# A change to a kernel

A Trainium2 kernel in raw Bass. Each change is traced through the code before it is run; then its result is given, and at the end why.

## The inputs

From the reference program:

~~~python
kernel_name = 'mk_adaln_d2_jaxref_r8_93f8ba'
~~~

The reference program's inputs, by name, type and shape:

~~~text
L0_attn_x: float32 [8, 512, 128]
L0_attn_Wq: float32 [128, 128]
L0_attn_bq: float32 [128]
L0_attn_Wk: float32 [128, 8]
L0_attn_bk: float32 [8]
L0_attn_Wv: float32 [128, 8]
L0_attn_bv: float32 [8]
L0_attn_Wo: float32 [128, 128]
L0_attn_bo: float32 [128]
L0_ffn_wg: float32 [128, 8]
L0_ffn_w1: float32 [8, 128, 512]
L0_ffn_b1: float32 [8, 512]
L0_ffn_w2: float32 [8, 512, 128]
L0_ffn_b2: float32 [8, 128]
L0_c: float32 [8, 128]
L0_wmod: float32 [128, 768]
L1_attn_qkv_w: float32 [384, 128]
L1_attn_temperature: float32 [16, 1, 1]
L1_attn_proj_w: float32 [128, 128]
L1_attn_proj_b: float32 [128]
L1_ffn_wqkv: float32 [2, 128, 1536]
L1_ffn_q_scale: float32 [2, 64]
L1_ffn_k_scale: float32 [2, 64]
L1_ffn_wo: float32 [2, 512, 128]
L1_ffn_ln_g: float32 [2, 128]
L1_ffn_ln_b: float32 [2, 128]
L1_ffn_w1: float32 [2, 128, 682]
L1_ffn_b1: float32 [2, 682]
L1_ffn_w2: float32 [2, 341, 128]
L1_ffn_b2: float32 [2, 128]
L1_c: float32 [8, 128]
L1_wmod: float32 [128, 768]
~~~

## The kernel

This version passes the check below. Parts that the changes do not touch are left out, as marked.

~~~python
import math
from contextlib import ExitStack, contextmanager
import numpy as np
import concourse.bass as bass
from concourse import mybir
F32 = mybir.dt.float32
BF16 = mybir.dt.bfloat16
I32 = mybir.dt.int32
ALU = mybir.AluOpType
ACT = mybir.ActivationFunctionType
AX = mybir.AxisListType
P = 128
B, N, C = 8, 512, 128
NT = B * N
H, D = 16, 8
UNITS = 4
UH = H // UNITS
CH = N // P
PARTS = 3
TERMS = PARTS * PARTS
RK = TERMS * D
RM = RK + PARTS
VW = 32
# ... lines 24 to 26 left out
PAIRS, HD = 4, 64
INNER = 2 * PAIRS * HD
W = 64
WIN = W + P
HID = C * 4 * 2 // 3
HC = -(-HID // P)
# ... lines 33 to 35 left out
class Program:
    def __init__(self, nc, ctx, ins):
        self.nc, self.ctx, self.ins, self.sems = nc, ctx, ins, {}
# ... lines 39 to 41 left out
    def sb(self, name, shape, dt=F32):
        self.count += 1
        return self.held[-1].enter_context(self.nc.sbuf_tensor(f"{name}_sb{self.count}", shape, dt))
# ... lines 45 to 53 left out
        return self.sems[name]
    def dram(self, name, shape, dt=F32):
        return self.nc.dram_tensor(name, shape, dt, kind="Internal").ap()
def setup(g):
    nc, ins = g.nc, g.ins
    g.bank = [g.ctx.enter_context(nc.psum_tensor(f"bank{i}", [P, 512], F32)) for i in range(8)]
# ... lines 60 to 66 stand in the diff
    cT = g.sb("cT", [P, 2, B])
    sil = g.sb("sil", [P, 2, B])
    tmp = g.sb("mod_tmp", [P, 4, 2 * B])
    wmod = g.sb("wmod", [P, 2, 6 * C])
    ld, prod = g.sem("setup_loaded"), g.sem("mod_products")
    v, ex = g.sem("setup_vector"), g.sem("exp_of_c")
    with nc.Block() as block:
# ... lines 74 to 89 stand in the diff
                    at = 16 * j + 8 * layer
                    mm = pe.matmul(g.bank[0][:, at:at + B], wmod[:, layer, j * C:(j + 1) * C],
                                   sil[:, layer, :], start=(layer + j == 0), stop=True, skip_group_check=True)
            mm.then_inc(prod, 1)
        @block.vector
        def _(dve):
            n = 0
            def step(ins_):
                nonlocal n
# ... lines 99 to 105 stand in the diff
            step(dve.tensor_scalar(sil[:, :, :], sil[:, :, :], 1.0, None, ALU.add))
            step(dve.reciprocal(sil[:, :, :], sil[:, :, :]))
            step(dve.tensor_tensor(sil[:, :, :], sil[:, :, :], cT[:, :, :], ALU.mult))
            dve.wait_ge(prod, 1)
            step(dve.tensor_copy(g.mod[:, :, :], g.bank[0][:, 0:96].rearrange("p (j b) -> p j b", j=6)))
            for j in (1, 4):
                step(dve.tensor_scalar(g.mod[:, j, :], g.mod[:, j, :], 1.0, None, ALU.add))
            for j in (2, 5):
                step(dve.tensor_scalar(tmp[:, 0, :], g.mod[:, j, :], 0.0, 2.0, ALU.is_ge, ALU.mult))
                step(dve.tensor_scalar(tmp[:, 1, :], tmp[:, 0, :], -1.0, None, ALU.add))
# ... lines 116 to 119 left out
def setup_projection(g):
# ... lines 121 to 154 left out
    with nc.Block() as block:
        @block.sync
        def _(sp):
            for dst, src in ((g.wq[:, :, :, :], g.ins["wqkv"]), (g.pcol[:, 0:5], g.ins["pcol"]),
                             (g.rope[:, :, :], g.ins["rope"]), (g.bv[:, :], g.ins["bv"])):
                sp.dma_start(dst, src).then_inc(s["setup"], 16)
# ... lines 161 to 168 left out
        def _(dve):
            dve.wait_ge(s["setup"], 64)
            dve.reciprocal(g.pcol[:, 5:6], g.pcol[:, 4:5]).then_inc(s["setup_dve"], 1)
# ... lines 172 to 179 left out
def norm_load(g, sp, m, slot, x):
    sp.dma_start(g.xn[:, slot, :], x).then_inc(g.ns[f"x_loaded{slot}"], 16)
def norm_mean(g, pe, m, slot):
    s = g.ns
    pe.wait_ge(s[f"x_loaded{slot}"], m * 8 + (16 - 8 * slot))
    pe.wait_ge(s["xc"], m)
    pe.matmul(g.bank[0][:, :], g.mean_w[:, :], g.xn[:, slot, :], start=True, stop=True).then_inc(s["mean"], 1)
def norm_center(g, dve, m, slot):
# ... lines 188 to 191 left out
    dve.tensor_tensor(g.xnc[:, slot, :], g.xn[:, slot, :], g.bank[0][:, :], ALU.subtract).then_inc(s["xc"], 1)
# ... lines 193 to 202 left out
        mm = pe.matmul(g.bank[1][:, c:c + 1], g.sq[:, c * P:(c + 1) * P], g.mean_w[:, 0:1],
                       start=True, stop=True, skip_group_check=True)
    mm.then_inc(s["var"], 1)
def norm_epsilon(g, dve, m):
# ... lines 207 to 209 left out
    dve.tensor_scalar(g.nvar[:, :], g.bank[1][:, 0:CH], LN_EPS, None, ALU.add).then_inc(s["veps"], 1)
def norm_power(g, pool, m):
    s = g.ns
    pool.wait_ge(s["veps"], m + 1)
    pool.wait_ge(s["spread"], m)
    pool.tensor_tensor(g.nrstd[:, :], g.nvar[:, :], g.minus_half[:, 0:CH], ALU.pow).then_inc(s["rstd"], 1)
def norm_repeat(g, dve, m):
# ... lines 217 to 219 left out
    dve.tensor_copy(g.nspread[:, :, :], g.nrstd[:, :].unsqueeze(2).broadcast_to([P, CH, P]))\
       .then_inc(s["spread"], 1)
def norm_spread(g, pe, m):
    s = g.ns
    pe.wait_ge(s["spread"], m + 1)
    for c in range(CH):
        mm = pe.matmul(g.bank[1][:, c * P:(c + 1) * P], g.nspread[:, c, :], g.ident[:, :],
                       start=True, stop=True, skip_group_check=True)
    mm.then_inc(s["rstd_psum"], 1)
def norm_finish(g, dve, m, slot, scale, shift, col, readers):
# ... lines 230 to 236 left out
    at = slice(col, col + 1) if isinstance(col, int) else bass.ds(col, 1)
    dve.tensor_scalar(g.h[:, :], g.xh[:, :], g.mod[:, scale, at], g.mod[:, shift, at], ALU.mult, ALU.add)\
       .then_inc(s["h"], 1)
def project(g, layer, x):
    nc, s = g.nc, g.ps
    lo, hi = B * layer, B * (layer + 1)
    base = B * layer
    def qk_bank(slot, w):
        return g.bank[2 + 2 * slot + w]
    with nc.Block() as block:
        @block.sync
        def _(sp):
# ... lines 249 to 263 left out
            sp.wait_ge(s["parts_stored"], hi * 2 * PARTS * 16)
            sp.wait_ge(s["v_stored"], hi * 17)
        @block.tensor
        def _(pe):
# ... lines 268 to 272 left out
            def batch(it, slot, last):
# ... lines 274 to 292 left out
                for c in range(CH):
                    mm = pe.matmul(g.bank[6][:, c * C:(c + 1) * C], g.h[:, c * P:(c + 1) * P],
                                   g.wq[:, layer, 4 if layer == 0 else 2, :], start=(c == 0), stop=True,
                                   skip_group_check=True)
# ... lines 297 to 323 left out
        def _(act):
# ... lines 325 to 332 left out
            def batch(it, slot, last):
                if layer == 0:
                    norm_ahead(square, it, slot, last)
                for w in range(2):
                    act.wait_ge(s["rot"], it * 2 + w + 1)
                    act.wait_ge(s["parts_stored"], it * 2 * PARTS * 16)
                    act.activation(g.parts[:, w, 0, :], g.qk[:, 2 * slot + w, :], ACT.Copy).then_inc(s["part1"], 1)
# ... lines 340 to 343 left out
                for w in range(2):
                    act.wait_ge(s["res1"], it * 2 + w + 1)
                    act.activation(g.parts[:, w, 1, :], g.res[:, w, :], ACT.Copy).then_inc(s["part2"], 1)
# ... lines 347 to 351 left out
        def _(pool):
# ... lines 353 to 360 left out
            def batch(it, slot, last):
                if layer == 0:
                    norm_ahead(power_norm, it, slot, last)
                for w in range(2):
                    pool.wait_ge(s["part1"], it * 2 + w + 1)
                    pool.wait_ge(s["part3"], it * 2 + 2)
                    pool.tensor_tensor(g.res[:, w, :], g.qk[:, 2 * slot + w, :], g.parts[:, w, 0, :],
                                       ALU.subtract).then_inc(s["res1"], 1)
# ... lines 369 to 372 left out
                for w in range(2):
                    pool.wait_ge(s["part2"], it * 2 + w + 1)
                    pool.tensor_tensor(g.parts[:, w, 2, :], g.res[:, w, :], g.parts[:, w, 1, :],
                                       ALU.subtract).then_inc(s["part3"], 1)
# ... lines 377 to 381 left out
        def _(dve):
            def rotate(it, w, slot):
                dve.wait_ge(s["qk_psum"], it * 4 + 2 * w + 1)
                dve.wait_ge(s["rot"], it * 2)
                dve.scalar_tensor_tensor(out=g.ra[:, w, :], in0=g.bank[2 + 2 * w][:, :],
                                         scalar=g.pcol[:, 2 * w:2 * w + 1], in1=g.rope[:, 0, :],
                                         op0=ALU.add, op1=ALU.mult).then_inc(s["ra"], 1)
                dve.wait_ge(s["qk_psum"], it * 4 + 2 * w + 2)
                dve.scalar_tensor_tensor(out=g.rb[:, w, :], in0=g.bank[3 + 2 * w][:, :],
                                         scalar=g.pcol[:, 2 * w + 1:2 * w + 2], in1=g.rope[:, 1, :],
                                         op0=ALU.add, op1=ALU.mult).then_inc(s["rb"], 1)
# ... lines 393 to 395 left out
                dve.tensor_tensor(g.qk[:, 2 * slot + w, :], g.ra[:, w, :], g.rb[:, w, :], ALU.add).then_inc(s["rot"], 1)
# ... lines 397 to 461 left out
            paired(dve, lo, hi, batch)
def setup_attention(g):
    nc = g.nc
    g.Q = g.sb("Q", [RM, UNITS, UH, N], BF16)
    g.K = g.sb("K", [RM, UNITS, UH, N], BF16)
    g.V = g.sb("V", [P, UNITS, CH, UH * VW])
# ... lines 468 to 488 stand in the diff
    with nc.Block() as block:
        @block.sync
        def _(sp):
            sp.dma_start(g.wo[:, :, :, :], g.ins["wo"]).then_inc(g.as_["setup"], 16)
            sp.dma_start(g.bo[:, :], g.ins["bo"]).then_inc(g.as_["setup"], 16)
# ... lines 494 to 500 stand in the diff
    lo, hi = B * layer, B * (layer + 1)
    per = CH * UH
    scale = float(D) ** -0.5 if causal else 1.0
    SA, SB, OB, MB, YB = g.bank[0:3], g.bank[3:5], g.bank[5], g.bank[6], g.bank[7]
    hk = (lambda h: 0) if causal else (lambda h: h)
    LOADS = 13 * 16
    def first_query(k):
        return P * k if causal else 0
    def batches(engine, batch):
        batch(lo, True, False)
        with engine.Fori(lo + 1, hi - 1) as i:
# ... lines 512 to 517 left out
    with nc.Block() as block:
        @block.sync
        def _(sp):
            def load(i, u):
                it, q = (i, u) if u < UNITS else (i + 1, u - UNITS)
                slot = q
                for part in range(PARTS):
                    src = g.qk_dram[it, 0, q, part].rearrange("d h n -> d (h n)")
                    for t in range(PARTS):
                        r = (PARTS * part + t) * D
                        sp.dma_start(g.Q[r:r + D, slot, :, :].rearrange("d h n -> d (h n)"), src)\
                          .then_inc(g.loaded[slot], 16)
                    src = g.qk_dram[it, 1, q].rearrange("s d h n -> (s d) h n")
                    r = PARTS * part * D
                    if causal:
                        sp.dma_start(g.K[r:r + PARTS * D, slot, 0, :], src[:, 0, :]).then_inc(g.loaded[slot], 16)
                    else:
                        sp.dma_start(g.K[r:r + PARTS * D, slot, :, :], src).then_inc(g.loaded[slot], 16)
# ... lines 536 to 547 stand in the diff
            def batch(i, first, last):
                for q in range(UNITS):
                    if not last or q == 0:
                        if not (first and q == 0):
                            sp.wait_ge(s["pv"], i * 16 + 4 * q)
                        load(i, q + 3)
                    u = m_unit(q, first, last)
                    if u is not None:
                        move_max(i, u)
                    if q == 2:
                        if not first:
                            store(i)
                        sp.dma_start(g.xres[:, :], x[i - lo]).then_inc(s["x_loaded"], 16)
# ... lines 561 to 566 left out
            sp.wait_ge(s["x_stored"], hi * 16)
        @block.tensor
        def _(pe):
            def a_tile(i, u, k, h):
                n = u * per + k * UH + h
                slot, ring = u % UNITS, n % (UNITS * per)
                out = SA[ring % 3]
                width = P * (k + 1) if causal else N
                if k + h == 0:
                    pe.wait_ge(g.loaded[slot], (i + u // UNITS) * LOADS + LOADS)
                if ring >= 3:
                    pe.wait_ge(s["a_max"], i * 64 + n - 2)
                elif ring == 0 and (u or lo):
                    pe.wait_ge(s["a_max"], i * 64 + n)
                mm = pe.matmul(out[:, 0:width], g.Q[0:RK, slot, h, k * P:(k + 1) * P],
                               g.K[0:RK, slot, hk(h), 0:width], start=True, stop=not causal)
                if causal:
# ... lines 584 to 634 stand in the diff
                pe.wait_ge(s["onorm"], i * 4 + q + 1)
                if w == 0:
                    pe.wait_ge(s["ytmp"], i)
                pe.matmul(YB[:, :], g.wo[:, layer, w, :], g.onorm[:, :], start=(w == 0), stop=(w == UNITS - 1),
                          skip_group_check=True).then_inc(s["yacc"], 1)
            def batch(i, first, last):
                for q in range(UNITS):
                    u, m = a_unit(q, last), m_unit(q, first, last)
                    for k in range(CH):
                        for h in range(UH):
# ... lines 645 to 661 stand in the diff
                    for h in range(UH):
                        a_tile(lo, u, k, h)
                turn_max(lo, u)
            batches(pe, batch)
            pv(hi, -1, CH - 1)
            out_project(hi, -2)
            turn_sums(hi, -1, None)
            spread_inverses(hi, -1)
            out_project(hi, -1)
        @block.scalar
        def _(act):
# ... lines 673 to 691 stand in the diff
                act.activation(g.osum[:, :], OB[:, :], ACT.Copy).then_inc(s["o_copied"], 1)
            def batch(i, first, last):
                for q in range(UNITS):
                    m = m_unit(q, first, last)
# ... lines 696 to 729 stand in the diff
                pool.wait_ge(s["x_stored"], (i - 1) * 16)
                pool.tensor_tensor(g.xnew[:, :], g.ytmp[:, :], g.xres[:, :], ALU.add).then_inc(s["xnew"], 1)
            def batch(i, first, last):
                for q in range(UNITS):
# ... lines 734 to 744 stand in the diff
            def maxima(i, u, k, h):
                n = u * per + k * UH + h
# ... lines 747 to 763 stand in the diff
                dve.tensor_tensor(g.onorm[:, :], g.osum[:, :], MB[:, :], ALU.mult).then_inc(s["onorm"], 1)
            def output(i):
                gate = g.mod[:, 2, bass.ds(i - 1, 1)] if not isinstance(i, int) else g.mod[:, 2, i - 1:i]
                dve.wait_ge(s["yacc"], i * 4)
                dve.wait_ge(s["xnew"], i - 1)
                dve.tensor_scalar(g.ytmp[:, :], YB[:, :], g.bo[:, layer:layer + 1], gate, ALU.add, ALU.mult)\
                   .then_inc(s["ytmp"], 1)
            def batch(i, first, last):
                for q in range(UNITS):
                    u = a_unit(q, last)
                    for k in range(CH):
# ... lines 775 to 785 stand in the diff
                    for h in range(UH):
                        maxima(lo, u, k, h)
            batches(dve, batch)
            invert_sums(hi, -1)
            normalise(hi, -1)
            output(hi)
def setup_experts(g):
# ... lines 793 to 795 left out
    g.htok = g.sb("htok", [P, NT // P, C])
# ... lines 797 to 804 left out
    with nc.Block() as block:
        @block.gpsimd
        def _(pool):
            pool.memset(g.htok[:, :, :], 0.0).then_inc(s["zeros"], 1)
        @block.sync
        def _(sp):
            sp.wait_ge(s["zeros"], 1)
# ... lines 812 to 816 left out
def gate(g, x):
    nc, s = g.nc, g.gs
    base = B
    with nc.Block() as block:
        @block.sync
        def _(sp):
# ... lines 823 to 826 left out
            sp.dma_start(g.wg[:, :], g.ins["wg"]).then_inc(s["setup"], 16)
            sp.dma_start(g.route_c[:, :], g.ins["route_c"]).then_inc(s["setup"], 16)
# ... lines 829 to 832 left out
        def _(pe):
# ... lines 834 to 849 left out
            pe.wait_ge(s["setup"], 32)
# ... lines 851 to 885 left out
def route(g):
# ... lines 887 to 895 left out
    base, ones = g.route_c[:, P + E:P + 2 * E], g.ones_w[:, 0:T]
# ... lines 897 to 900 left out
    with nc.Block() as block:
# ... lines 902 to 941 left out
        def _(act):
            act.wait_ge(s["vec"], 2)
            act.activation(ex, big, ACT.Exp).then_inc(s["sq"], 1)
# ... lines 945 to 1050 left out
def combine(g, x1, x2):
    nc, s = g.nc, g.gs
    gathered = [g.sem(f"g_gathered{i}") for i in range(2)]
    with nc.Block() as block:
# ... lines 1055 to 1073 left out
        def _(dve):
            def batch(it, slot, last):
                at, col = slice(it * CH, (it + 1) * CH), slice(it, it + 1)
                if not isinstance(it, int):
                    at, col = bass.ds(it * CH, CH), bass.ds(it, 1)
# ... lines 1079 to 1182 left out
    base = 3 * B
# ... lines 1184 to 1231 left out
def local_layers(g, x_in, x_mid, x_out, x3):
    nc, s = g.nc, g.ls
    lo, hi = 0, 2 * B
    NU, NH, HH = CH * PAIRS, 2 * PAIRS, HD // 2
    S, TB, OB, PB, KB, XB, YB = g.bank[0:2], g.bank[2], g.bank[3], g.bank[4], g.bank[5], g.bank[6], g.bank[7]
    MB = (PB, KB)
# ... lines 1238 to 1256 left out
    with nc.Block() as block:
# ... lines 1258 to 1296 left out
        def _(pe):
# ... lines 1298 to 1334 left out
            def scores(it, n, first):
# ... lines 1336 to 1340 left out
                for e in range(2):
# ... lines 1342 to 1344 left out
                    mm = pe.matmul(out, g.identb[:, :], g.band[:, min(t, 1), :], start=False, stop=True,
                                   skip_group_check=True)
# ... lines 1347 to 1354 left out
            def pv(it, n):
# ... lines 1356 to 1360 left out
                for j in (1, 0) if t else (1,):
                    for e in range(2):
                        at = (2 * p + e) * HD
                        mm = pe.matmul(OB[HD * e:HD * (e + 1), p * P:(p + 1) * P], g.vt[:, t - 1 + j, at:at + HD],
                                       g.pt[:, n % 2, 2 * e + j, :], start=(j == 1), stop=(j == 0 or t == 0),
                                       skip_group_check=True)
                mm.then_inc(s["pv"], 1)
            def chain(it, n, layer):
# ... lines 1369 to 1390 left out
                if 9 <= n < 9 + HC:
                    j = n - 9
                    w, at = min(P, HID - j * P), HID + j * P
# ... lines 1394 to 1397 left out
                if 12 <= n < 12 + HC:
                    j = n - 12
                    w, at = min(P, HID - j * P), j * P
# ... lines 1401 to 1437 left out
        def _(act):
# ... lines 1439 to 1460 left out
            def exps(it, n, first):
# ... lines 1462 to 1464 left out
                for e in range(2):
                    last = act.activation(g.pe_[:, n % 2, e, :], S[n % 2][:, WIN * e:WIN * (e + 1)], ACT.Exp,
                                          bias=g.lnb[:, n % 4, e:e + 1],
                                          scale=g.linv[:, 0, n // PAIRS, 2 * (n % PAIRS) + e:2 * (n % PAIRS) + e + 1],
# ... lines 1469 to 1518 left out
        def _(pool):
# ... lines 1520 to 1528 left out
            def invert_norms(it, a, w):
                pool.wait_ge(s["clip"], it * 2 * CH + 2 * a + w + 1)
                if w == 0:
                    pool.wait_ge(s["exp"], after(it, NU, 4 * (a - 3)))
# ... lines 1533 to 1545 left out
            def normalise(it, n):
                pool.wait_ge(s["exp"], it * NU + n + 1)
                pool.wait_ge(s["turned"], after(it, NU, n - 1))
                pool.wait_ge(s["rsum"], it * NU + n + 1)
# ... lines 1550 to 1552 left out
            def chain(it, n, layer):
                if n == 7:
                    pool.wait_ge(s["veps"], it)
                    pool.wait_ge(s["spread"], it - 1)
# ... lines 1557 to 1577 left out
        def _(dve):
            def rotate(it, a, w, layer):
# ... lines 1580 to 1586 left out
                for lower, upper in ((slice(0, HH), slice(HH, HD)), (slice(HH, HD), slice(0, HH))):
                    dve.tensor_tensor(g.lt2[:, :, lower], psum[:, :, upper],
                                      table(1, lower).broadcast_to([P, NH, HH]), ALU.mult).then_inc(s["t2"], 1)
            def sum_squares(it, a, w):
# ... lines 1591 to 1593 left out
                dve.reduce_sum(g.lss[:, w, :], g.lsq[:, w, :, :], AX.X).then_inc(s["ss"], 1)
# ... lines 1595 to 1605 left out
            def copy_v(it, a):
                dve.wait_ge(s["v_psum"], it * CH + a + 1)
                dve.wait_ge(s["pv"], after(it, NU, 4 * (a - 2)))
# ... lines 1609 to 1617 left out
            def maxima(it, n):
                at = it * NU + n
                dve.wait_ge(s["scores"], at + 1)
                dve.reduce_max(g.lmx[:, n % 4, :], S[n % 2][:, 0:2 * WIN].rearrange("p (e n) -> p e n", e=2),
                               AX.X).then_inc(s["max"], 1)
                dve.wait_ge(s["max"], at + 1)
# ... lines 1624 to 1628 left out
            def inverse_sum(it, n):
                dve.wait_ge(s["exp"], it * NU + n + 1)
                dve.reciprocal(g.lrs[:, n % 4, :], g.lsm[:, n % 4, :]).then_inc(s["rsum"], 1)
            def mlp(it, n, layer):
                if 10 <= n < 10 + HC:
                    j = n - 10
                    w, at = min(P, HID - j * P), 3 + HC + j
# ... lines 1636 to 1639 left out
                if 13 <= n < 13 + HC:
# ... lines 1641 to 1645 left out
                    dve.scalar_tensor_tensor(out=g.hm[0:w, j, :], in0=YB[0:w, :],
                                             scalar=g.lcol[0:w, layer, 3 + j:4 + j], in1=g.gl[0:w, j, :],
                                             op0=ALU.add, op1=ALU.mult).then_inc(s["hidden"], 1)
            def chain(it, n, layer):
                if n == 4:
# ... lines 1651 to 1658 left out
                    dve.tensor_tensor(g.x1l[:, :], g.xr[:, :], YB[:, :], ALU.add).then_inc(s["x1"], 1)
                if n == 5:
                    dve.wait_ge(s["mean"], it)
                    dve.wait_ge(s["xh"], it - 1)
                    dve.tensor_tensor(g.cxc[:, :], g.s2[:, :], YB[:, :], ALU.subtract).then_inc(s["xc"], 1)
                if n == 6:
                    dve.wait_ge(s["var"], it)
                    dve.wait_ge(s["rstd"], it - 1)
                    dve.tensor_scalar(g.cvar[:, :], YB[:, 0:CH], LN_EPS, None, ALU.add).then_inc(s["veps"], 1)
                if n == 7:
                    dve.wait_ge(s["rstd"], it)
                    dve.wait_ge(s["rstd_psum"], it - 1)
                    dve.tensor_copy(g.cspread[:, :, :], g.crs[:, :].unsqueeze(2).broadcast_to([P, CH, P]))\
                       .then_inc(s["spread"], 1)
# ... lines 1673 to 1680 left out
                if n == 15:
# ... lines 1682 to 1684 left out
                    dve.scalar_tensor_tensor(out=x2[:, :], in0=YB[:, :], scalar=col(layer, 2), in1=g.x1l[:, :],
                                             op0=ALU.add, op1=ALU.add).then_inc(s["x2"], 1)
                    if layer == 1:
# ... lines 1688 to 1690 left out
                        dve.scalar_tensor_tensor(out=g.xo[:, :], in0=x2[:, :], scalar=gate, in1=g.xf[:, :],
                                                 op0=ALU.mult, op1=ALU.add).then_inc(s["final"], 1)
# ... lines 1693 to 1712 left out
            for a in range(2):
                for j in range(6 if a == 0 else 4):
                    projections(0, a, j, 0)
            passes(dve, batch, drain)
def build(nc, ins, out):
    with ExitStack() as ctx:
# ... lines 1719 to 1725 stand in the diff
        g.slots_by_expert = g.slots.rearrange("(e s p) c -> e p s c", e=E, p=P)
        g.answers_by_expert = g.answers.rearrange("(e s p) c -> e p s c", e=E, p=P)
        setup(g)
        with g.memory():
            setup_projection(g)
            with g.memory():
                setup_attention(g)
                project(g, 0, ins["xT"])
                attend(g, 0, ins["xT"], x1)
# ... lines 1735 to 1746 left out
        with g.memory():
            setup_local(g)
            local_layers(g, hx, hy, out, x3)
def heads_to_partitions(w):
    lead = w.shape[:-1]
    return np.ascontiguousarray(
# ... lines 1753 to 1761 stand in the diff
    freqs = (1.0 / np.float32(10000.0) ** (np.arange(0, D, 2, dtype=np.float32) / np.float32(D))).astype(np.float32)
    ang = (pos[:, None] * freqs[None, :]).astype(np.float32)
    cos, sin = np.cos(ang).T, np.sin(ang).T
    c8, s8 = np.concatenate([cos, -cos]), np.concatenate([sin, sin])
    rope = np.stack([heads_to_partitions(np.tile(t, (H, 1)).T).T for t in (c8, s8)], 1).astype(np.float32)
    tri = (i[:, None] <= i[None, :]).astype(np.float32)
    e = np.arange(E, dtype=np.float32)
    route_c = np.concatenate([tri, np.tile(np.concatenate([E - e, e * CAP, np.ones(E)]), (P, 1))], 1)
    half = np.arange(0, HD, 2, dtype=np.float32)
    f = 1.0 / np.float32(10000.0) ** (half / np.float32(HD))
    ang = (pos[:, None] * f[None, :]).astype(np.float32)
    ang = np.concatenate([ang, ang], -1)
    power = (pos - N // 2) / np.float32(W // 2)
    xs = ((half + np.float32(0.4 * HD)) / np.float32(1.4 * HD))[None, :] ** power[:, None]
    xs = np.concatenate([xs, xs], -1)
    sign = np.concatenate([-np.ones(HD // 2), np.ones(HD // 2)])
    xs_q = xs * QK_SCALE
    tables = [np.cos(ang) * xs_q, np.sin(ang) * sign * xs_q, np.cos(ang) / xs, np.sin(ang) * sign / xs]
    xpos = np.stack([t.reshape(CH, P, HD).transpose(1, 0, 2) for t in tables], 1).astype(np.float32)
    j = np.arange(WIN)
    seen = (j[None, :] >= i[:, None]) & (j[None, :] <= i[:, None] + W)
# ... lines 1783 to 1789 stand in the diff
    turn = np.r_[D // 2:D, 0:D // 2]
    def turned(w):
        return w.reshape(*w.shape[:-1], H, D)[..., turn].reshape(w.shape)
    def heads(w):
        return np.tile(w, (1,) * (w.ndim - 1) + (H,))
    wq, wk, wv = a["L0_attn_Wq"], heads(a["L0_attn_Wk"]), heads(a["L0_attn_Wv"])
    bq, bk = a["L0_attn_bq"], heads(a["L0_attn_bk"])
    zero = np.zeros((C, C), np.float32)
    w1 = a["L1_attn_qkv_w"].T
    wqkv = np.stack([
        np.stack([h2p(wq), h2p(turned(wq)), h2p(wk), h2p(turned(wk)), wv, zero], 1),
        np.stack([h2p(w1[:, 0:C]), h2p(w1[:, C:2 * C]), w1[:, 2 * C:3 * C], zero, zero, zero], 1)], 1)
# ... lines 1802 to 1808 left out
    def columns(w, n, width=P):
# ... lines 1810 to 1839 left out
def kernel(**inputs):
# ... lines 1841 to 1845 left out
    ins = {k[3:]: nc.dram_tensor(k, v.shape, mybir.dt.from_np(v.dtype), kind="ExternalInput").ap()
# ... lines 1847 to 1851 left out
~~~

## The check

Each version is built for the chip and then run in the instruction-level simulator with its race detector on. The run must end, and the outputs must be finite and agree with the reference within bounds. A version can fail by a data race, a semaphore race, a deadlock, NaN or inf, wrong values, a read of memory that it has not written, or a refusal by the build. The simulator fills memory that was never written with NaN and refuses most reads of bytes that still belong to an earlier tile.

## Change 1, to the kernel above

~~~diff
--- before.py
+++ after.py
@@ -60,7 +60,6 @@
     g.ident = g.sb("ident", [P, P])
     g.identb = g.sb("identb", [P, P], BF16)
     g.mean_w = g.sb("mean_w", [P, P])
-    g.sel_sum = g.sb("sel_sum", [P, UH])
     g.maskf = g.sb("maskf", [P, 2, P])
     g.mask = g.sb("mask", [P, 2, P], BF16)
     g.mod = g.sb("mod", [P, 6, 2 * B])
@@ -74,16 +73,16 @@
         @block.sync
         def _(sp):
             for dst, src in ((g.ident[:, :], ins["ident"]), (g.mean_w[:, :], ins["mean_w"]),
-                             (g.sel_sum[:, :], ins["sel_sum"]), (g.maskf[:, :, :], ins["masks"]),
+                             (g.maskf[:, :, :], ins["masks"]),
                              (cT[:, :, :], ins["cT"]), (wmod[:, :, :], ins["wmod"])):
                 sp.dma_start(dst, src).then_inc(ld, 16)
         @block.scalar
         def _(act):
-            act.wait_ge(ld, 96)
+            act.wait_ge(ld, 80)
             act.activation(sil[:, :, :], cT[:, :, :], ACT.Exp, scale=-1.0).then_inc(ex, 1)
         @block.tensor
         def _(pe):
-            pe.wait_ge(ld, 96)
+            pe.wait_ge(ld, 80)
             pe.wait_ge(v, 5)
             for layer in range(2):
                 for j in range(6):
@@ -99,7 +98,7 @@
                 n += 1
                 ins_.then_inc(v, 1)
                 dve.wait_ge(v, n)
-            dve.wait_ge(ld, 96)
+            dve.wait_ge(ld, 80)
             step(dve.tensor_copy(g.identb[:, :], g.ident[:, :]))
             step(dve.tensor_copy(g.mask[:, :, :], g.maskf[:, :, :]))
             dve.wait_ge(ex, 1)
@@ -468,21 +467,23 @@
     g.wo = g.sb("wo", [P, 2, UNITS, C])
     g.bo = g.sb("bo", [P, 2])
     g.M = g.sb("M", [P, 2, CH, UH])
-    g.mneg = g.sb("mneg", [UH, N])
-    g.mres = g.sb("mres", [UH, N])
-    g.mparts = g.sb("mparts", [UH, PARTS, N], BF16)
-    g.probs = g.sb("probs", [P, 2, UH, N])
+    g.mres = g.sb("mres", [P, CH, UH])
+    g.mcols = g.sb("mcols", [P, CH, UH, PARTS], BF16)
+    g.mrows = g.sb("mrows", [UH * PARTS, N], BF16)
+    g.probs = g.sb("probs", [P, CH, UH, N])
+    g.zero = g.sb("zero", [P, CH * UH * VW])
+    g.seen = g.sb("seen", [P, 1])
     g.osum = g.sb("osum", [P, N])
-    g.rsum = g.sb("rsum", [P, CH * UH])
-    g.rspread = g.sb("rspread", [P, CH * UH, VW])
+    g.rsum = g.sb("rsum", [P, CH, UH])
+    g.rspread = g.sb("rspread", [P, CH, UH, VW])
     g.onorm = g.sb("onorm", [P, N])
     g.xres = g.sb("xres", [P, N])
     g.ytmp = g.sb("ytmp", [P, N])
     g.xnew = g.sb("xnew", [P, N])
     g.as_ = {n: g.sem("a_" + n) for n in (
-        "setup", "a_scores", "a_max", "max_turned", "mneg", "mres", "mpart2", "mpart3", "m_stored",
-        "m_loaded", "b_scores", "exp", "pv", "o_copied", "sums", "rsum", "rspread", "spread", "onorm", "yacc", "x_loaded", "ytmp", "xnew",
-        "x_stored")}
+        "setup", "ones_set", "zero_set", "a_scores", "a_max", "max_turned", "mpart1", "mres", "mpart2", "mpart3", "mrows",
+        "m_loaded", "b_scores", "exp", "masked", "pv", "o_copied", "sums", "rsum", "rspread", "spread", "onorm", "yacc",
+        "x_loaded", "ytmp", "xnew", "x_stored")}
     g.loaded = [g.sem(f"a_loaded{i}") for i in range(UNITS)]
     g.attention_setups += 1
     n_setup = g.attention_setups
@@ -494,7 +495,10 @@
             sp.wait_ge(g.as_["setup"], 32 * n_setup)
         @block.gpsimd
         def _(pool):
-            pool.memset(g.K[64:RM, :, :, :], 1.0)
+            pool.memset(g.K[64:RM, :, :, :], 1.0).then_inc(g.as_["ones_set"], 1)
+            pool.wait_ge(g.as_["ones_set"], n_setup)
+            pool.memset(g.zero[:, :], 0.0).then_inc(g.as_["zero_set"], 1)
+            pool.wait_ge(g.as_["zero_set"], n_setup)
 def attend(g, layer, x, x_out):
     nc, s = g.nc, g.as_
     causal = layer == 0
@@ -536,12 +540,10 @@
                 sp.dma_start(g.V[:, slot, :, :], g.v_dram[it].rearrange(
                     "c p (u m) -> p c u m", u=UNITS)[:, :, q, :]).then_inc(g.loaded[slot], 16)
             def move_max(i, u):
-                at = i * 4 + u
-                sp.wait_ge(s["mpart3"], at + 1)
-                sp.dma_start(g.m_dram, g.mparts[:, :, :]).then_inc(s["m_stored"], 16)
-                sp.wait_ge(s["m_stored"], at * 16 + 16)
-                sp.dma_start(g.Q[RK:RM, u % UNITS, :, :], g.m_dram.rearrange("h s n -> s h n"))\
-                    .then_inc(s["m_loaded"], 16)
+                sp.wait_ge(s["mrows"], i * 4 + u + 1)
+                for h in range(UH):
+                    sp.dma_start(g.Q[RK:RM, u % UNITS, h, :], g.mrows[PARTS * h:PARTS * (h + 1), :])\
+                        .then_inc(s["m_loaded"], 16)
             def store(i):
                 sp.wait_ge(s["xnew"], i)
                 sp.dma_start(x_out[i - lo - 1], g.xnew[:, :]).then_inc(s["x_stored"], 16)
@@ -584,51 +586,51 @@
                     mm = pe.matmul(out[:, width - P:width], g.identb[:, :], g.mask[:, 0, :], start=False, stop=True)
                 mm.then_inc(s["a_scores"], 1)
             def turn_max(i, u):
-                pe.wait_ge(s["a_max"], i * 64 + (u + 1) * per)
-                pe.wait_ge(s["mneg"], 2 * (i * 4 + u))
+                pe.wait_ge(s["mpart3"], i * 4 + u + 1)
+                pe.wait_ge(s["mrows"], i * 4 + u)
                 if u >= 2:
                     pe.wait_ge(s["onorm"], i * 4 + u - 2)
                 for k in range(CH):
-                    mm = pe.transpose(MB[0:UH, k * P:(k + 1) * P], g.M[:, u % 2, k, :], g.ident[:, :])
+                    mm = pe.matmul(MB[0:UH * PARTS, k * P:(k + 1) * P],
+                                   g.mcols[:, k, :, :].rearrange("p h s -> p (h s)"), g.identb[:, :],
+                                   start=True, stop=True, skip_group_check=True)
                 mm.then_inc(s["max_turned"], 1)
             def b_tile(i, q, k, h):
                 n = q * per + k * UH + h
                 t0 = first_query(k)
                 if k + h == 0:
-                    pe.wait_ge(s["m_loaded"], i * 64 + 16 * q + 16)
+                    pe.wait_ge(s["m_loaded"], (i * 4 + q + 1) * 16 * UH)
                 if n >= 2 or not isinstance(i, int) or i:
                     pe.wait_ge(s["exp"], i * 64 + n - 1)
-                mm = pe.matmul(SB[n % 2][:, t0:N], g.K[0:RM, q, hk(h), k * P:(k + 1) * P],
-                               g.Q[0:RM, q, h, t0:N], start=True, stop=not causal)
-                if causal:
-                    mm = pe.matmul(SB[n % 2][:, t0:t0 + P], g.identb[:, :], g.mask[:, 1, :], start=False, stop=True)
-                mm.then_inc(s["b_scores"], 1)
+                pe.matmul(SB[n % 2][:, t0:N], g.K[0:RM, q, hk(h), k * P:(k + 1) * P],
+                          g.Q[0:RM, q, h, t0:N], start=True, stop=True).then_inc(s["b_scores"], 1)
             def pv(i, q, k):
                 t0 = first_query(k)
                 slot = q % UNITS
-                pe.wait_ge(s["exp"], i * 64 + q * per + (k + 1) * UH)
+                if causal:
+                    pe.wait_ge(s["masked"], i * 16 + q * CH + k + 1)
+                else:
+                    pe.wait_ge(s["exp"], i * 64 + q * per + (k + 1) * UH)
                 if k == 0:
                     pe.wait_ge(s["o_copied"], i * 4 + q)
                 for h in range(UH):
                     mm = pe.matmul(OB[VW * h:VW * (h + 1), t0:N], g.V[:, slot, k, VW * h:VW * (h + 1)],
-                                   g.probs[:, k % 2, h, t0:N], start=(k == 0), stop=(k == CH - 1),
+                                   g.probs[:, k, h, t0:N], start=(k == 0), stop=(k == CH - 1),
                                    skip_group_check=True)
                 mm.then_inc(s["pv"], 1)
             def turn_sums(i, q, m):
                 pe.wait_ge(s["o_copied"], i * 4 + q + 1)
                 pe.wait_ge(s["onorm"], i * 4 + q)
                 if m is not None:
-                    pe.wait_ge(s["mneg"], 2 * (i * 4 + m + 1))
+                    pe.wait_ge(s["mrows"], i * 4 + m + 1)
                 for k in range(CH):
-                    mm = pe.matmul(MB[:, UH * k:UH * (k + 1)], g.osum[:, k * P:(k + 1) * P], g.sel_sum[:, :],
-                                   start=True, stop=True, skip_group_check=True)
+                    mm = pe.transpose(MB[:, k * P:(k + 1) * P], g.osum[:, k * P:(k + 1) * P], g.ident[:, :])
                 mm.then_inc(s["sums"], 1)
             def spread_inverses(i, q):
                 pe.wait_ge(s["rspread"], i * 4 + q + 1)
                 for k in range(CH):
-                    mm = pe.matmul(MB[:, k * P:(k + 1) * P],
-                                   g.rspread[:, UH * k:UH * (k + 1), :].rearrange("p h w -> p (h w)"), g.ident[:, :],
-                                   start=True, stop=True, skip_group_check=True)
+                    mm = pe.transpose(MB[:, k * P:(k + 1) * P], g.rspread[:, k, :, :].rearrange("p h w -> p (h w)"),
+                                      g.ident[:, :])
                 mm.then_inc(s["spread"], 1)
             def out_project(i, q):
                 w = q % UNITS
@@ -645,17 +647,17 @@
                             if u is not None:
                                 a_tile(i, u, k, h)
                             b_tile(i, q, k, h)
-                            if (k, h) == (0, 1) and m is not None:
+                            if (k, h) == (1, 3) and m is not None:
                                 turn_max(i, m)
-                            if h == 1 and k:
+                            if h == 3 and k:
                                 pv(i, q, k - 1)
-                            elif h == 1 and not (first and q == 0):
+                            elif h == 3 and not (first and q == 0):
                                 pv(i, q - 1, CH - 1)
-                            if (k, h) == (0, 3) and not (first and q < 2):
+                            if (k, h) == (1, 1) and not (first and q < 2):
                                 out_project(i, q - 2)
-                            if (k, h) == (2, 0) and not (first and q == 0):
+                            if (k, h) == (2, 1) and not (first and q == 0):
                                 turn_sums(i, q - 1, m)
-                            if (k, h) == (2, 3) and not (first and q == 0):
+                            if (k, h) == (3, 1) and not (first and q == 0):
                                 spread_inverses(i, q - 1)
             for u in range(2):
                 for k in range(CH):
@@ -673,19 +675,15 @@
             def exp(i, q, k, h):
                 n = q * per + k * UH + h
                 t0 = first_query(k)
-                if h == 0 and (q * CH + k >= 2 or not isinstance(i, int) or i):
-                    act.wait_ge(s["pv"], i * 16 + q * CH + k - 1)
+                if h == 0 and (q or not isinstance(i, int) or i):
+                    act.wait_ge(s["pv"], i * 16 + q * CH + k - 3)
                 act.wait_ge(s["b_scores"], i * 64 + n + 1)
-                act.activation(g.probs[:, k % 2, h, t0:N], SB[n % 2][:, t0:N], ACT.Exp, scale=scale)\
+                act.activation(g.probs[:, k, h, t0:N], SB[n % 2][:, t0:N], ACT.Exp, scale=scale)\
                    .then_inc(s["exp"], 1)
-            def negate(i, u):
+            def copy_rows(i, u):
                 act.wait_ge(s["max_turned"], i * 4 + u + 1)
-                act.wait_ge(s["mpart3"], i * 4 + u)
-                act.activation(g.mneg[:, :], MB[0:UH, :], ACT.Copy, scale=-1.0).then_inc(s["mneg"], 1)
-            def first_part(i, u):
-                act.wait_ge(s["max_turned"], i * 4 + u + 1)
-                act.wait_ge(s["m_stored"], (i * 4 + u) * 16)
-                act.activation(g.mparts[:, 0, :], MB[0:UH, :], ACT.Copy, scale=-1.0).then_inc(s["mneg"], 1)
+                act.wait_ge(s["m_loaded"], (i * 4 + u) * 16 * UH)
+                act.activation(g.mrows[:, :], MB[0:UH * PARTS, :], ACT.Copy).then_inc(s["mrows"], 1)
             def copy_out(i, q):
                 act.wait_ge(s["pv"], i * 16 + 4 * q + 4)
                 act.wait_ge(s["onorm"], i * 4 + q)
@@ -696,34 +694,45 @@
                     for k in range(CH):
                         for h in range(UH):
                             exp(i, q, k, h)
-                            if not (first and q == 0):
-                                if (k, h) == (0, 3):
-                                    copy_out(i, q - 1)
-                            if m is not None:
-                                if (k, h) == (0, 1):
-                                    negate(i, m)
-                                if (k, h) == (0, 2):
-                                    first_part(i, m)
+                            if (k, h) == (1, 1) and not (first and q == 0):
+                                copy_out(i, q - 1)
+                            if (k, h) == (2, 0) and m is not None:
+                                copy_rows(i, m)
             for u in range(2):
-                negate(lo, u)
-                first_part(lo, u)
+                copy_rows(lo, u)
             batches(act, batch)
             copy_out(hi, -1)
         @block.gpsimd
         def _(pool):
             def split_max(i, u):
                 at = i * 4 + u
-                pool.wait_ge(s["mneg"], 2 * at + 2)
-                pool.wait_ge(s["mpart3"], at)
-                pool.tensor_tensor(g.mres[:, :], g.mneg[:, :], g.mparts[:, 0, :], ALU.subtract).then_inc(s["mres"], 1)
-                pool.wait_ge(s["m_stored"], at * 16)
-                pool.tensor_tensor(g.mparts[:, 1, :], g.mneg[:, :], g.mparts[:, 0, :], ALU.subtract)\
-                    .then_inc(s["mpart2"], 1)
+                m = g.M[:, u % 2, :, :]
+                pool.wait_ge(s["a_max"], i * 64 + (u + 1) * per)
+                pool.wait_ge(s["max_turned"], at)
+                pool.tensor_tensor(g.mcols[:, :, :, 0], m, g.zero[:, 0:per].rearrange("p (k h) -> p k h", h=UH),
+                                   ALU.add).then_inc(s["mpart1"], 1)
+                pool.wait_ge(s["mpart1"], at + 1)
+                pool.tensor_tensor(g.mres[:, :, :], m, g.mcols[:, :, :, 0], ALU.subtract).then_inc(s["mres"], 1)
                 pool.wait_ge(s["mres"], at + 1)
+                pool.tensor_tensor(g.mcols[:, :, :, 1], g.mres[:, :, :],
+                                   g.zero[:, 0:per].rearrange("p (k h) -> p k h", h=UH), ALU.add).then_inc(s["mpart2"], 1)
                 pool.wait_ge(s["mpart2"], at + 1)
-                pool.wait_ge(s["m_loaded"], at * 16)
-                pool.tensor_tensor(g.mparts[:, 2, :], g.mres[:, :], g.mparts[:, 1, :], ALU.subtract)\
+                pool.tensor_tensor(g.mcols[:, :, :, 2], g.mres[:, :, :], g.mcols[:, :, :, 1], ALU.subtract)\
                     .then_inc(s["mpart3"], 1)
+            def mask_future(i, q, k):
+                t0 = first_query(k)
+                pool.wait_ge(s["exp"], i * 64 + q * per + (k + 1) * UH)
+                at = g.probs[:, k, :, t0:t0 + P]
+                pool.tensor_tensor(g.seen[:, 0:1], at[:, UH - 1, 0:1], g.zero[:, 0:1], ALU.add)
+                pool.affine_select(at, at, [[0, UH], [1, P]], ALU.is_ge, 0.0, base=0, channel_multiplier=-1)\
+                    .then_inc(s["masked"], 1)
+            def repeat_inverses(i, q):
+                pool.wait_ge(s["rsum"], i * 4 + q + 1)
+                pool.wait_ge(s["spread"], i * 4 + q)
+                pool.tensor_tensor(g.rspread[:, :, :, :],
+                                   g.rsum[:, :, :].unsqueeze(3).broadcast_to([P, CH, UH, VW]),
+                                   g.zero[:, :].rearrange("p (k h w) -> p k h w", h=UH, w=VW), ALU.add)\
+                    .then_inc(s["rspread"], 1)
             def residual(i):
                 pool.wait_ge(s["ytmp"], i)
                 pool.wait_ge(s["x_loaded"], i * 16)
@@ -734,11 +743,17 @@
                     m = m_unit(q, first, last)
                     if m is not None:
                         split_max(i, m)
-                    if q == 1 and not first:
-                        residual(i)
+                    for k in range(CH):
+                        if k == 2 and not (first and q == 0):
+                            repeat_inverses(i, q - 1)
+                        if causal:
+                            mask_future(i, q, k)
+                        if (q, k) == (1, 1) and not first:
+                            residual(i)
             for u in range(2):
                 split_max(lo, u)
             batches(pool, batch)
+            repeat_inverses(hi, -1)
             residual(hi)
         @block.vector
         def _(dve):
@@ -747,17 +762,16 @@
                 ring = n % (UNITS * per)
                 width = P * (k + 1) if causal else N
                 if k + h == 0 and (u >= 2 or lo):
-                    dve.wait_ge(s["max_turned"], i * 4 + u - 1)
+                    dve.wait_ge(s["mpart3"], i * 4 + u - 1)
                 dve.wait_ge(s["a_scores"], i * 64 + n + 1)
-                dve.reduce_max(g.M[:, u % 2, k, h:h + 1], SA[ring % 3][:, 0:width], AX.X).then_inc(s["a_max"], 1)
+                dve.reduce_max(g.M[:, u % 2, k, h:h + 1], SA[ring % 3][:, 0:width], AX.X, negate=True)\
+                   .then_inc(s["a_max"], 1)
             def invert_sums(i, q):
                 dve.wait_ge(s["sums"], i * 4 + q + 1)
                 dve.wait_ge(s["rspread"], i * 4 + q)
-                dve.reciprocal(g.rsum[:, :], MB[:, 0:CH * UH]).then_inc(s["rsum"], 1)
-                dve.wait_ge(s["rsum"], i * 4 + q + 1)
-                dve.wait_ge(s["spread"], i * 4 + q)
-                dve.tensor_copy(g.rspread[:, :, :], g.rsum[:, :].unsqueeze(2).broadcast_to([P, CH * UH, VW]))\
-                   .then_inc(s["rspread"], 1)
+                dve.reciprocal(g.rsum[:, :, :],
+                               MB[:, :].rearrange("p (k h v) -> p k h v", h=UH, v=VW)[:, :, :, D])\
+                   .then_inc(s["rsum"], 1)
             def normalise(i, q):
                 dve.wait_ge(s["spread"], i * 4 + q + 1)
                 dve.wait_ge(s["yacc"], i * 4 + q)
@@ -775,11 +789,11 @@
                         for h in range(UH):
                             if u is not None:
                                 maxima(i, u, k, h)
-                            if (k, h) == (1, 1) and q == 1 and not first:
+                            if (k, h) == (1, 2) and q == 1 and not first:
                                 output(i)
-                            if (k, h) == (2, 1) and not (first and q == 0):
+                            if (k, h) == (2, 2) and not (first and q == 0):
                                 invert_sums(i, q - 1)
-                            if (k, h) == (3, 1) and not (first and q == 0):
+                            if (k, h) == (3, 3) and not (first and q == 0):
                                 normalise(i, q - 1)
             for u in range(2):
                 for k in range(CH):
@@ -1719,7 +1733,6 @@
         g = Program(nc, ctx, ins)
         g.qk_dram = g.dram("qk_dram", [2 * B, 2, UNITS, PARTS, D, UH, N], BF16)
         g.v_dram = g.dram("v_dram", [2 * B, CH, P, H * VW])
-        g.m_dram = g.dram("m_dram", [UH, PARTS, N], BF16)
         x1, x2, x3, hx, hy = (g.dram(n, [B, P, N]) for n in ("x1", "x2", "x3", "hx", "hy"))
         g.slots = g.dram("slots", [E * CAP, C])
         g.answers = g.dram("answers", [E * CAP, C])
@@ -1753,9 +1766,6 @@
         np.moveaxis(w.reshape(*lead, UNITS, UH, D), -1, -2).reshape(*lead, C))
 def constants():
     i = np.arange(P)
-    sel = np.zeros((P, UH), np.float32)
-    for h in range(UH):
-        sel[VW * h + D, h] = 1.0
     later = (i[None, :] > i[:, None])
     masks = np.stack([np.where(later, NEG, 0.0), np.where(later.T, NEG, 0.0)], 1).astype(np.float32)
     pos = np.arange(N, dtype=np.float32)
@@ -1783,7 +1793,7 @@
     band = np.stack([np.where(seen & (j >= W)[None, :], 0.0, NEG), np.where(seen, 0.0, NEG)], 1)
     return {"route_c": route_c.astype(np.float32), "xpos": np.ascontiguousarray(xpos),
             "band": band.astype(np.float32),
-            "ident": np.eye(P, dtype=np.float32), "mean_w": np.full((P, P), 1.0 / C, np.float32), "sel_sum": sel,
+            "ident": np.eye(P, dtype=np.float32), "mean_w": np.full((P, P), 1.0 / C, np.float32),
             "masks": masks, "rope": np.ascontiguousarray(rope)}
 def layouts(a):
     h2p = heads_to_partitions
~~~

### Trace

1. Hunks in order.
 - Setup: `sel_sum` and its DMA go; three waits on `ld` drop from 96 to 80.
 - `setup_attention`: `mneg`, `mparts` go. `mcols`, `mrows`, `zero`, `seen` are new. `mres`, `rsum`, `rspread` are reshaped and `probs` has 4 slots. The semaphore list changes.
 - Pool setup: memset of `zero`.
 - SP `move_max`: four SBUF-to-SBUF DMAs, no DRAM hop.
 - PE: `turn_max` multiplies `mcols` by `identb`; `b_tile` loses the mask; `pv` waits `masked`; both sum turns become transposes; schedule points move.
 - ACT: `copy_rows`, `exp` waits k-3, `copy_out` at (1,1).
 - Pool: `split_max`, `mask_future`, `repeat_inverses`.
 - DVE: negated max, strided reciprocal, moved points.
 - `m_dram` and the `sel` constant go.

2. Setup count. The list now has ident, mean_w, maskf, cT and wmod: 5 × 16 = 80, the full count. Outside setup, the only printed uses of `sel_sum` were in `turn_sums` and the constants, and both are gone.

3. Space. `probs` grows from 16 to 32 KiB per partition and `zero` adds 2. `mneg`, old `mres` and `mparts` release 2+2+3; `mrows` adds 1. Net is about +12 KiB. Printed attention buffers come to about 91 KiB; the rest is partly unseen, so no total forms, but nothing printed nears 208 KiB.

4. Max data path. DVE writes -max into `M[:, u%2, k, h]` through `negate=True`. Pool forms part 0 = bf16(m+0), mres = m-part0, part 1 = bf16(mres), part 2 = mres-part1. The signs match the old `scale=-1.0` copies. `turn_max` has lhsT [128,12] and rhs identity [128,128], giving [12,128] in `MB`, row 3h+s. Identity products of bf16 values are exact in fp32 and copy exactly to bf16. `mrows[3h:3h+3]` goes to `Q[72:75, slot, h, :]`, three partitions each. `K[72:75]` holds the ones. Values agree.

5. Are the split's reuses guarded? `mcols` write for unit at waits `max_turned` ≥ at, so PE has read unit at-1, and PE had waited `mpart3`, so Pool's own reads of `mres` are complete too. Each read after write on Pool waits `mpart1`, `mres` or `mpart2`. DVE overwrites M slot u%2 after `mpart3` ≥ i*4+u-1, meaning unit u-2 is split. Guarded.

6. `m_loaded`: 4 DMAs × 16 = 64 per unit. `b_tile` for i=0, q=0 waits 64; q=3 waits 256. `copy_rows` for unit at waits at*64 before overwriting `mrows`, so DMAs of two units never share the count in flight. Partial completions cannot mimic the total.

7. `m_unit` is left out. The old `turn_max` early in pass q needed `a_max` for a whole unit, and units 0 and 1 are turned in the prologue, so m is read as q+1, None at the first q=0. MB at `turn_max` (1,3): could normalise(q-2) still read it? For u=1 there is no `onorm` wait inside `turn_max`. However `out_project(i, q-2)` at (1,1) precedes it and waits `onorm` ≥ i*4+q-1, exactly unit q-2. In the first batch at q=1, MB held only max rows, covered by the `mrows` wait. Then `turn_sums` at (2,1) waits `mrows` ≥ i*4+m+1, and `spread_inverses` waits `rspread`, which follows DVE's reciprocal read. At the last q=3, m is None and MB was last read by normalise(q-2), awaited by `onorm`. The bank has no overlapping users.

8. Does a cycle arise? Middle pass q:
 - PE (0,3): pv(q-1,3) waits masked(q-1,3); Pool did that before split_max(m).
 - PE (1,3): turn_max waits split_max(m), whose inputs were complete in q-1; pv(q,0) waits masked(q,0), needing only exp(0,*), and `o_copied` for q-1, from ACT at (1,1), whose pv count is met by PE (0,3).
 - PE (2,1): needs copy_rows after exp(2,0); b_tile(2,0) is already issued.
 - DVE (2,2): needs a_tile(2,2), after turn_sums. Then rsum, then Pool repeat at k=2.
 - PE (2,3): pv(q,1) waits masked(q,1), which Pool did before its k=2 repeat.
 - PE (3,1): rspread, then DVE normalise at (3,3). a_tile(3,0) and (3,1) need maxima (2,1) and (2,2), available.
 At q=1, residual waits `ytmp` from DVE (1,2), which needs `yacc` from PE (1,1); Pool raised masked(1,1) first. The chain is acyclic.

9. Probs slots. Slot k's previous reader is pv(q-1,k), making the count i*16+q*4+k-3, as waited. First pass lo=0, q=0 uses four fresh slots. Layer 1 at i=8, q=0, k=3 waits 128, already reached. The final pv(hi,-1,3) waits masked hi*16 = 128 in layer 0; 8 batches × 16 gives 128.

10. Mask. In `probs` the partition is the key and the free index the query. The select computes query - key ≥ 0 and keeps it, else 0. Old `masks[:,1]` put NEG where key > query: same set. Only the 128-column diagonal needs it, since columns start at t0. Could the unmasked exp overflow to inf? It needs a future score above the visible max by about 88/0.354 = 249 raw; eight-wide dot products of normalised inputs make that unlikely.

11. `seen` is written by each mask with no increment. Is that a write-write race? All writes are on Pool, the same partitions belong to the same Q7 core, and the Trainium skill's GPSIMD page has each core take the next instruction only after finishing its share. Nothing reads `seen`. The same per-core order puts its probe read before the in-place select. The detector's treatment of this is the uncertain point.

12. Sums. Transposing `osum` puts head h's sum at column 32h+8 of each query block; `[:, :, :, D]` picks it, shape [P,4,4]. Pool broadcasts it to [P,4,4,32] plus a zero tile of 512 columns, all in SBUF. Transposing returns it to row 32h+w. `rsum` reuse waits `rspread`, and `rspread` reuse waits `spread`. Transposes are fp32 to fp32. Unused V columns were already multiplied by zeros in the old selection, so a NaN there would have shown.

13. `ones_set` and `zero_set` wait `n_setup`, once per setup. Each is incremented once per call, so the counts fit.

14. Weighing: no certain fault appears. The riskiest access is Pool's in-place mask over ACT's `probs`, closed by `pool.wait_ge(s["exp"], i * 64 + q * per + (k + 1) * UH)` and PE's wait on `masked`. The residual risk is the unsignalled `seen` write and select being called a data race. The forecast is a pass.

Verdict before the run: it passes the check (chance of passing: 77 in 100).

### Result

The version failed with a data race.

~~~text
RaceCondition: Single-core race (core 0)
WRITE(probs_sb47) without proper synchronization with prior op READ(probs_sb47) which is Pool instruction #60, but this WRITE is only synchronized with Pool instructions through #59.
Prior Instruction I-3719 :  PL TensorTensor wait:S[a_exp]>=4 out=[dt.float32@seen_sb49_set:[[1, 128], [1, 1]]] in=[dt.float32@probs_sb47_set+1536:[[8192, 128], [1, 1]], dt.float32@zero_sb48_set:[[512, 128], [1, 1]]] op=AluOpType.add 
Current Instruction I-3720 :  PL TensorScalarAffineSelect out=[dt.float32@probs_sb47_set:[[8192, 128], [512, 4], [1, 128]]] in=[R[Pool_zero], dt.float32@probs_sb47_set:[[8192, 128], [512, 4], [1, 128]]] base=0 pattern=[[0, 4], [1, 128]] channel_multiplier=-1 compare_op=AluOpType.is_ge fill_value=nan  update:S[a_masked]++1
~~~

## Trying a fix

Step 11 names this pair but takes Q7 core order as sufficient. The message's prior instruction, I-3719 (Pool #60), is the added `pool.tensor_tensor(g.seen[:, 0:1], ...)`: it waits `a_exp` >= 4 and reads element 1536 of `probs`, which is head 3, query 0 of slot 0 (3 × 512). I-3720 is the `affine_select`, which rewrites columns 0 to 127 of all four heads, that element included. It carries no wait, so it is synchronized with Pool only through #59. The `exp` wait orders both after ACT, not one after the other. A repair must make the probe's completion visible before the select: an increment and a wait of its own. That wait also orders successive writes of `seen`. The other printed Pool chains, in `split_max` and `repeat_inverses`, already have such waits.

~~~diff
--- before.py
+++ after.py
@@ -483,4 +483,5 @@
     g.as_ = {n: g.sem("a_" + n) for n in (
         "setup", "ones_set", "zero_set", "a_scores", "a_max", "max_turned", "mpart1", "mres", "mpart2", "mpart3", "mrows",
+        "seen",
         "m_loaded", "b_scores", "exp", "masked", "pv", "o_copied", "sums", "rsum", "rspread", "spread", "onorm", "yacc",
         "x_loaded", "ytmp", "xnew", "x_stored")}
@@ -724,5 +725,6 @@
                 pool.wait_ge(s["exp"], i * 64 + q * per + (k + 1) * UH)
                 at = g.probs[:, k, :, t0:t0 + P]
-                pool.tensor_tensor(g.seen[:, 0:1], at[:, UH - 1, 0:1], g.zero[:, 0:1], ALU.add)
+                pool.tensor_tensor(g.seen[:, 0:1], at[:, UH - 1, 0:1], g.zero[:, 0:1], ALU.add).then_inc(s["seen"], 1)
+                pool.wait_ge(s["seen"], i * 16 + q * CH + k + 1)
                 pool.affine_select(at, at, [[0, UH], [1, P]], ALU.is_ge, 0.0, base=0, channel_multiplier=-1)\
                     .then_inc(s["masked"], 1)
~~~

Each mask raises `seen` once and waits for its own count, 1 for the first and 128 for the last of the causal layer, the same arithmetic as `masked`. The select then follows the probe's read, and the next probe follows the previous probe's write. No other engine uses the semaphore, so no cycle is added. One more semaphore is taken, and later accesses that the first race kept from being run could still fail; a pass is likely. Chance of passing: 83 in 100.

The patched version passed the check.

The pass confirms that the new wait removes the reported pair, though the patched version was not run on a chip. It cures that pair at its place for the checker; by the per-core order named below, a chip kept that pair in order without it. Neither an overlap between engines nor any part of the change is given up beyond one semaphore and one Pool wait per mask. "A repair must" is too strong: nothing reads `seen`, so dropping the probe's read would also end the conflict. Nor does `repeat_inverses` have a wait of that kind: it is one instruction, and it waits on DVE and PE.

## Why change 1 failed

The rule comes from the message: for this checker, an earlier Pool read needs a wait or an explicit drain before a later Pool write of the same bytes, and queue order does not count. Before the change no printed Pool instruction of `attend` touched `probs`; PE's mask matmul did the causal work.

A chip is not harmed by the named pair. Both operands start at partition 0, so each Q7 core stays in its own partitions, and the Trainium skill's GPSIMD page has it finish its share first.

The trace in hindsight. Step 11 went wrong in resting on per-core order on the chip, while the question was whether the race detector would accept it. It left that as "the uncertain point", and step 14 called the mask closed by the waits on `exp` and `masked`. Those order ACT before Pool and Pool before PE; neither stands between the two Pool instructions.

The printed code showed the need. In `split_max` every dependent Pool pair has its own wait, such as `pool.wait_ge(s["mpart1"], at + 1)`, and the setup even waits `ones_set` between two memsets. In the printed Pool code of `attend`, the `seen` instruction alone has no `then_inc`.

Step 14 named the two instructions as its residual risk, but by the `seen` write, which does not touch what the select writes; the probe's read of `probs` does. Within one pass `q`, the successive `seen` writes raised in step 11 were unordered by semaphore too; they were not the reported pair, and the patched version's wait on `seen` orders them as well. The counts in steps 3, 6 and 9 hold on recount.

To carry over. When a change has a Pool instruction read bytes that a later Pool instruction overwrites, look for a wait or an explicit drain that orders the two, since this checker does not count queue order. Judge the checker's verdict and harm on the chip as separate questions.
